# A change to a kernel

A Trainium2 kernel in raw Bass. Each change is traced through the code before it is run; then its result is given, and at the end why.

## The inputs

From the reference program:

~~~python
kernel_name = 'mk_seq_preln_d1_jaxref_r8_30cbd6'
_drawn_inputs = setup_inputs
def setup_inputs(seed: int=0):
    np.random.seed(seed)
    _w = jnp.asarray
    def _L0_attn_setup():
        import jax, jax.numpy as jnp
        import numpy as np
        DIM = 128
        B, N = (8, 512)
        EPS = 1e-06
        key = jax.random.key(seed)
        k1, k2, k3, k4 = jax.random.split(key, 4)
        x = jax.random.normal(k1, (B, N, DIM), dtype=jnp.float32)
        s = 1.0 / np.sqrt(DIM)
        W_qkv = jax.random.uniform(k2, (3 * DIM, DIM), jnp.float32, -s, s)
        W_out = jax.random.uniform(k3, (DIM, DIM), jnp.float32, -s, s)
        b_out = jax.random.uniform(k4, (DIM,), jnp.float32, -s, s)
        return {'x': x, 'W_qkv': W_qkv, 'W_out': W_out, 'b_out': b_out}
    _L0_attn_in = _L0_attn_setup()
    def _L0_ffn_setup():
        import math
        import jax, jax.numpy as jnp
        from jax import lax
        import numpy as np
        E = 16
        K = 2
        CF = 1.25
        key = jax.random.key(seed)
        k0, k1, k2, k3, k4 = jax.random.split(key, 5)
        B, S, D, H = (2, 256, 128, 128)
        scale = 0.02
        return {'x': jax.random.normal(k0, (B, S, D), dtype=jnp.float32), 'router_w': jax.random.normal(k1, (D, E), dtype=jnp.float32) * scale, 'gate_w': jax.random.normal(k2, (E, D, H), dtype=jnp.float32) * scale, 'up_w': jax.random.normal(k3, (E, D, H), dtype=jnp.float32) * scale, 'down_w': jax.random.normal(k4, (E, H, D), dtype=jnp.float32) * scale}
    _L0_ffn_in = _L0_ffn_setup()
    _d = {'L0_attn_x': _L0_attn_in['x'], 'L0_attn_W_qkv': _L0_attn_in['W_qkv'], 'L0_attn_W_out': _L0_attn_in['W_out'], 'L0_attn_b_out': _L0_attn_in['b_out'], 'L0_ffn_router_w': _L0_ffn_in['router_w'], 'L0_ffn_gate_w': _L0_ffn_in['gate_w'], 'L0_ffn_up_w': _L0_ffn_in['up_w'], 'L0_ffn_down_w': _L0_ffn_in['down_w']}
    _x0 = _d['L0_attn_x']
    _d['L0_attn_x'] = jax.random.normal(jax.random.fold_in(jax.random.key(seed), 1), (16, 256, 128), dtype=_x0.dtype)
    del _x0
    return _d
def setup_inputs(seed=0):
    import zlib
    import numpy as np
    out = dict(_drawn_inputs(seed))
    spreads = {}
    factors = {'L0_ffn_router_w': 8.0, 'L0_ffn_gate_w': 8.0, 'L0_ffn_up_w': 8.0, 'L0_ffn_down_w': 8.0}
    for name, (base, spread) in spreads.items():
        noise = np.random.default_rng([zlib.crc32(name.encode()), seed]).standard_normal(out[name].shape)
        drawn = base * np.exp(spread * noise) if base else spread * noise
        out[name] = jnp.asarray(drawn.astype(out[name].dtype))
    for name, factor in factors.items():
        out[name] = (out[name] * factor).astype(out[name].dtype)
    return out
~~~

## The kernel

This version passes the check below. Parts that the changes do not touch are left out, as marked.

~~~python
import concourse.bass as bass
from concourse import mybir
from concourse.alu_op_type import AluOpType as ALU
from contextlib import ExitStack
BLK = 128
def sizes(tokens, experts, choices):
    cap = -(-tokens * choices * 5 // (experts * 4))
    pitch = 2 * tokens
    rows = experts * pitch + BLK
    return cap, pitch, rows
def linear_attention_moe(nc, x, w_qkv, w_out, b_out, router_w, gate_w, up_w, down_w,
                         xbuf, y2, out):
# ... lines 13 to 16 left out
    P = 128
    NB, N, D = x.shape
    TB = N // P
    NT = NB * TB
    E = router_w.shape[1]
    K = 2
    NTOK = NB * N
    CAP, PITCH, _ = sizes(NTOK, E, K)
    SPARE = E * PITCH
    LEV = NTOK // BLK
# ... lines 27 to 32 stand in the diff
    PAIRS = U // 2
    STATIC = K * NTOK // BLK // U
    MINTURNS = STATIC + 1
    MAXN = K * NTOK // BLK + E
    XR, YR, WR = 8, 16, 8
# ... lines 38 to 57 stand in the diff
        ident = sb("ident", [P, P])
        tri_f = sb("tri_f", [P, P])
        before = sb("before", [P, P], BF16)
        ones_bf = sb("ones_bf", [P, P], BF16)
        ln_eps = sb("ln_eps", [P, 1])
        warm = sb("warm", [P, 1])
        tok_i = sb("tok_i", [P, NT], I32)
# ... lines 65 to 69 left out
        base_bf = sb("base_bf", [P, TB, E], BF16)
        base_e = sb("base_e", [P, E])
        step_i = sb("step_i", [P, LEV], I32)
        step_f = sb("step_f", [P, LEV])
# ... lines 74 to 86 stand in the diff
        wraw = sb("wraw", [P, NT, K])
        under = sb("under", [P, HALF, K, E])
        kept = sb("kept", [P, NT, K])
        wts = sb("wts", [P, NT, K])
        st1 = sb("st1", [P, NT, 6])
# ... lines 92 to 112 stand in the diff
        active = sb("active", [P, LEV, E])
        ones_l = sb("ones_l", [P, LEV * E])
        cum = sb("cum", [P, LEV * E])
        rowv = sb("rowv", [P, LEV * E])
# ... lines 117 to 128 left out
        ye = sb("ye", [P, YR, D])
        dst = sb("dst", [P, YR], U32)
        yg = sb("yg", [P, NT, K, D])
        d_w, d_bias, d_ew = sem("d_w"), sem("d_bias"), sem("d_ew")
# ... lines 133 to 139 stand in the diff
        t_names = ("cnt_ps tail active cum blocks turns rowv match rowp rows_ps rows eblk tables "
                   "z ez esum rsum wraw rank_ps under kept wts").split()
        T = {n: sem("t_" + n) for n in t_names}
        d_tail = sem("d_tail")
# ... lines 144 to 148 left out
        d_yg = [sem(f"d_yg{g}") for g in range(NT // G)]
        f_sum, f_out = sem("f_sum"), sem("f_out")
        p_mul, p_sum, p_out = sem("p_mul"), sem("p_sum"), sem("p_out")
        d_out = sem("d_out")
        def need(eng, s, n):
            if n > 0:
                eng.wait_ge(s, n)
        block = ctx.enter_context(nc.Block())
# ... lines 157 to 172 stand in the diff
                at, engines=[eng.engine], min_val=0, max_val=last,
                skip_runtime_bounds_check_because="DVE makes the table from the experts' numbers and PITCH")[1]
        def turns_of(eng):
            return eng.value_load(turns_i[0:1, 0:1], min_val=0, max_val=-(-MAXN // U) - MINTURNS) + MINTURNS
# ... lines 177 to 189 left out
                step([(divmod(m - k, PAIRS) if 0 <= m - k < PAIRS * STATIC else None) for k in range(3)])
            with eng.Fori(STATIC, turns) as i:
                for m in range(PAIRS + 2):
                    step([((i, m - k) if 0 <= m - k < PAIRS else None) for k in range(3)])
# ... lines 194 to 208 stand in the diff
            sp.wait_ge(c_tail, 3)
            sp.dma_start(xbuf[SPARE:SPARE + BLK, :], tailrows[:, :]).then_inc(d_tail, 16)
            sp.wait_ge(T["tail"], 1)
            _, rows = nc.values_load_multi_w_load_instructions(
                tail_i[0:1, 0:E], engines=[sp.engine], min_val=0, max_val=SPARE - BLK,
                skip_runtime_bounds_check_because="an expert keeps NTOK rows at most of its PITCH")
            for r in rows:
                sp.dma_start(xbuf[bass.ds(r, BLK), :], tailrows[:, :]).then_inc(d_tail, 16)
            sp.wait_ge(T["rows"], 1)
            turns = turns_of(sp)
            first_rows = table_of(sp, row_i, 0, SPARE)
            sp.wait_ge(d_tail, 16 * (E + 1))
            sp.wait_ge(d_sc, 16 * NT * K)
            def load_turn(i, rows):
                for u in range(U):
                    if u % 2 == 0 and (not isinstance(i, int) or i > 0):
                        sp.wait_ge(B["xeT_ps"], pairs_to(sp, i, u // 2 + 1 - PAIRS))
                        held(sp, i)
                        sp.wait_ge(B["dst"], pairs_to(sp, i, u // 2 + 1 - PAIRS))
                        held(sp, i)
                    v = slot_of(i, u, XR)
                    sp.dma_start(xe[:, v, :], xbuf[bass.ds(rows[u], BLK), :]).then_inc(d_xe[v], 16)
            load_turn(0, first_rows)
            for i in range(1, STATIC):
                load_turn(i, table_of(sp, row_i, i, SPARE))
            with sp.Fori(STATIC, turns) as i:
                load_turn(i, table_of(sp, row_i, i, SPARE))
            sp.wait_ge(y_all, 1)
            for g in range(0, NT // G, 2):
                sp.dma_start(yg[:, G * g:G * g + G, :, :], y2_t[:, G * g:G * g + G, :, :]).then_inc(d_yg[g], 16)
# ... lines 239 to 245 stand in the diff
            nc.gpsimd.memset(zeros[:, :], 0.0).then_inc(c_pool, 1)
            nc.gpsimd.memset(ident[:, :], 0.0).then_inc(c_pool, 1)
            nc.gpsimd.memset(tri_f[:, :], 1.0).then_inc(c_pool, 1)
            nc.gpsimd.memset(tailrows[:, :], 0.0).then_inc(c_pool, 1)
            pool.wait_ge(c_pool, 4)
            nc.gpsimd.affine_select(out=ident[:, :], in_=ident[:, :], compare_op=ALU.not_equal, fill=1.0,
# ... lines 252 to 256 left out
            nc.gpsimd.iota(tok_i[:, :], pattern=[[K * P, NT]], base=0, channel_multiplier=K).then_inc(c_pool, 1)
# ... lines 258 to 261 left out
            nc.gpsimd.memset(tailrows[:, TOKEN:TOKEN + 1], float(K * NTOK)).then_inc(c_tail, 1)
            pool.wait_ge(c_tail, 2)
            pool.sem_inc(c_tail, 1)
# ... lines 265 to 270 stand in the diff
                    t, col = TB * g + c // K, (TB * g) * K + c
                    nc.gpsimd.indirect_dma_start(
                        out=xbuf, out_offset=bass.IndirectOffsetOnAxis(ap=slots[:, col:col + 1], axis=0),
                        in_=xf[:, t, :], in_offset=None,
                        bounds_check=last_row, oob_is_err=False).then_inc(d_sc, 16)
            for g in range(NB):
# ... lines 277 to 297 left out
                else:
                    pool.wait_ge(d_ye[v], 16 * (STATIC * U // YR))
            pool.sem_inc(y_all, 1)
# ... lines 301 to 373 stand in the diff
            turns = turns_of(act)
            def xeT_copy(i, p):
                act.wait_ge(B["xeT_ps"], pairs_to(act, i, p + 1))
                held(act, i)
                nc.scalar.activation(xeT[:, p % 2, :], banks[p % 2][:, 0:2 * P], ACT.Copy).then_inc(B["xeT"], 1)
            def silu(i, p):
                act.wait_ge(B["gu_ps"], pairs_to(act, i, p + 1))
                held(act, i)
                nc.scalar.activation(sg[:, p % 2, :], banks[2 + p % 2][:, 0:2 * P], ACT.Silu).then_inc(B["sg"], 1)
            def y_copy(i, p):
# ... lines 384 to 391 left out
                nc.scalar.activation(ye[:, v:v + 2, :], banks[4 + p % 2][:, 0:2 * D].rearrange("p (b d) -> p b d", b=2),
                                     ACT.Copy).then_inc(B["ye"], 1)
            def step(now):
                for stage, pair in zip((xeT_copy, silu, y_copy), now):
                    if pair is not None:
                        stage(*pair)
            in_turns(act, turns, step)
            act.wait_ge(y_all, 1)
            for g in range(1, NT // G, 2):
                act.dma_start(yg[:, G * g:G * g + G, :, :], y2_t[:, G * g:G * g + G, :, :]).then_inc(d_yg[g], 16)
            for j in range(NT):
                if of_pool(j):
                    act.wait_ge(d_yg[j // G], 16)
                    for k in range(K):
                        ins = nc.scalar.activation(yg[:, j, k, :], yg[:, j, k, :], ACT.Copy, scale=wts[:, j, k:k + 1])
                    ins.then_inc(p_mul, 1)
        @block.vector
        def _(dve):
            nc.vector.memset(ln_eps[:, :], LN_EPS).then_inc(c_dve, 1)
            nc.vector.memset(ones_bf[:, :], 1.0).then_inc(c_dve, 1)
            nc.vector.memset(vsb[:, :, :, 0], 1.0).then_inc(c_dve, 1)
            nc.vector.memset(seen[:, 0, :, :], 0.0).then_inc(c_dve, 1)
            nc.vector.memset(ew_sb[:, E, :], 0.0).then_inc(c_dve, 1)
            nc.vector.memset(ones_l[:, :], 1.0).then_inc(c_dve, 1)
            dve.wait_ge(c_pool, 12)
            nc.vector.tensor_copy(before[:, :], tri_f[:, :]).then_inc(c_dve, 1)
            nc.vector.tensor_copy(iota_e[:, :], iota_i[:, :]).then_inc(c_dve, 1)
            nc.vector.tensor_copy(base_bf[:, :, :], base_i[:, :, :]).then_inc(c_dve, 1)
            nc.vector.tensor_copy(base_e[:, :], base_i[:, 0, :]).then_inc(c_dve, 1)
            nc.vector.tensor_copy(xf[:, :, TOKEN], tok_i[:, :]).then_inc(c_dve, 1)
# ... lines 422 to 461 stand in the diff
            def zz_of(q):
                dve.wait_ge(S["den"], q + 1)
                nc.vector.reciprocal(zz[:, q % R, :], den[:, q % R, :]).then_inc(S["zz"], 1)
            def x1_of(q):
                dve.wait_ge(S["zz"], q + 1)
                dve.wait_ge(S["xb"], q + 1)
                for j in range(TB):
                    t = TB * q + j
                    ins = nc.vector.scalar_tensor_tensor(out=xa[:, t, :], in0=attention_sums(q)[:, j, 1:], scalar=zz[:, q % R, j:j + 1],
                                                         in1=xa[:, t, :], op0=ALU.mult, op1=ALU.add)
                ins.then_inc(S["x1"], 1)
# ... lines 473 to 479 stand in the diff
                for j in range(TB):
                    ins = nc.vector.bn_aggr(mv2[:, q % R, j, :], st2[:, q % R, j, :])
# ... lines 482 to 498 stand in the diff
                nc.vector.tensor_tensor(oh[:, tiles(q), :, :], iota_e[:, :].unsqueeze(1).unsqueeze(1).to_broadcast([P, TB, K, E]),
                                        tix[:, q % R, :, 0:K].unsqueeze(3).to_broadcast([P, TB, K, E]),
                                        ALU.is_equal).then_inc(S["oh"], 1)
            def tag_of(q):
                nc.vector.tensor_copy(xf[:, tiles(q), FIRST], tix[:, q % R, :, 0]).then_inc(S["tag"], 1)
            def seen_first(q):
                dve.wait_ge(S["oh"], q + 1)
                need(dve, S["s2"], q)
                nc.vector.tensor_tensor(seen[:, TB * q + 1, :, :], seen[:, TB * q, :, :], oh[:, TB * q, :, :], ALU.add).then_inc(S["s1"], 1)
            def seen_second(q):
                dve.wait_ge(S["s1"], q + 1)
                nc.vector.tensor_tensor(seen[:, TB * q + 2, :, :], seen[:, TB * q + 1, :, :], oh[:, TB * q + 1, :, :],
                                        ALU.add).then_inc(S["s2"], 1)
            def sel_of(q):
                dve.wait_ge(S["rank"], q + 1)
                rows = banks[7][:, 0:TB * E].rearrange("p (t e) -> p t e", t=TB)
                nc.vector.tensor_tensor(sel[:, q % R, :, :, :], rows.unsqueeze(2).to_broadcast([P, TB, K, E]), oh[:, tiles(q), :, :],
                                        ALU.mult).then_inc(S["sel"], 1)
            def slots_of(q):
                dve.wait_ge(S["sel"], q + 1)
# ... lines 519 to 535 stand in the diff
            cnt = banks[6][:, 0:E]
            nc.vector.tensor_tensor(tail_i[:, :], cnt, base_e[:, :], ALU.add).then_inc(T["tail"], 1)
            nc.vector.tensor_tensor(active[:, :, :], cnt.unsqueeze(1).to_broadcast([P, LEV, E]),
                                    step_f[:, :].unsqueeze(2).to_broadcast([P, LEV, E]), ALU.is_gt).then_inc(T["active"], 1)
            dve.wait_ge(T["active"], 1)
            nc.vector.tensor_tensor_scan(cum[:, :], ones_l[:, :], active[:, :, :].rearrange("p b e -> p (b e)"), 0.0,
                                         ALU.mult, ALU.add).then_inc(T["cum"], 1)
            nc.vector.tensor_tensor(lev(rowv), active[:, :, :], rowc[:, :, :], ALU.mult).then_inc(T["rowv"], 1)
# ... lines 544 to 546 left out
            nc.vector.scalar_tensor_tensor(out=match[:, :], in0=cum[:, :], scalar=place1[:, 0:1], in1=rowv[:, :],
                                           op0=ALU.is_equal, op1=ALU.mult).then_inc(T["match"], 1)
            dve.wait_ge(T["blocks"], 1)
# ... lines 550 to 556 stand in the diff
            nc.vector.tensor_scalar(eblk_i[:, :], banks[7][:, 0:P], float(SPARE), 1.0 / PITCH, ALU.add, ALU.mult).then_inc(T["eblk"], 1)
# ... lines 558 to 563 stand in the diff
            def weights_and_targets(i, p):
                if p == 0:
                    experts.clear()
# ... lines 567 to 574 left out
                for u in (2 * p, 2 * p + 1):
# ... lines 576 to 583 left out
                    ins = nc.vector.tensor_scalar(dst[:, w:w + 1], xe[:, r, FIRST:FIRST + 1], of_block, xe[:, r, TOKEN:TOKEN + 1],
                                                  ALU.not_equal, ALU.add)
                ins.then_inc(B["dst"], 1)
            def hidden(i, p):
                dve.wait_ge(B["sg"], pairs_to(dve, i, p + 1))
                held(dve, i)
                nc.vector.tensor_tensor(hT[:, p % 2, :], sg[:, p % 2, :], banks[2 + p % 2][:, 2 * P:4 * P], ALU.mult).then_inc(B["hT"], 1)
            def sums_of_choices():
                dve.wait_ge(T["ez"], 1)
                nc.vector.reduce_sum(esum[:, :], ez[:, :, 0:E], AX).then_inc(T["esum"], 1)
# ... lines 594 to 596 left out
            def raw_weights():
                dve.wait_ge(T["rsum"], 1)
                nc.vector.tensor_tensor(wraw[:, :, :], ez[:, :, E:E + K], rsum[:, :].unsqueeze(2).to_broadcast([P, NT, K]),
                                        ALU.mult).then_inc(T["wraw"], 1)
            def under_capacity(h):
                need(dve, T["kept"], h)
                dve.wait_ge(T["rank_ps"], h + 1)
                ranks = banks[6 + h][:, 0:HALF * K * E].rearrange("p (t k e) -> p t k e", t=HALF, k=K)
                nc.vector.scalar_tensor_tensor(out=under[:, :, :, :], in0=ranks, scalar=float(CAP),
                                               in1=oh[:, h * HALF:(h + 1) * HALF, :, :], op0=ALU.is_lt,
                                               op1=ALU.mult).then_inc(T["under"], 1)
# ... lines 608 to 610 left out
            def weights():
                dve.wait_ge(T["wraw"], 1)
                dve.wait_ge(T["kept"], 2)
                nc.vector.tensor_tensor(wts[:, :, :], wraw[:, :, :], kept[:, :, :], ALU.mult).then_inc(T["wts"], 1)
# ... lines 615 to 639 left out
            mine = [j for j in range(NT) if not of_pool(j)]
            dve.wait_ge(T["wts"], 1)
            for n in range(0, len(mine), 2):
                for j in mine[n:n + 2]:
                    dve.wait_ge(d_yg[j // G], 16)
# ... lines 645 to 649 left out
        def _(pe):
            mm = nc.tensor.matmul
            pe.wait_ge(c_pool, 1)
# ... lines 653 to 665 stand in the diff
                ins.then_inc(S[name], 1)
# ... lines 667 to 709 stand in the diff
                r = banks[7][:, 0:TB * E].rearrange("p (t e) -> p t e", t=TB)
                mm(r, ones_bf[0:1, :], base_bf[0:1, :, :], start=True, stop=False)
                for k in range(K):
                    mm(r, ones_bf[:, :], seen[:, tiles(q), k, :], start=False, stop=False)
# ... lines 714 to 722 stand in the diff
            ins.then_inc(T["cnt_ps"], 1)
            pe.wait_ge(S["sel"], NB)
            pe.wait_ge(T["rowp"], 1)
            mm(banks[7][:, 0:P], rowp[:, 0:1].to_broadcast([P, P]), ident[:, :], start=True, stop=True).then_inc(T["rows_ps"], 1)
            pe.wait_ge(S["x1"], NB)
            def ranks_by_choice(h):
# ... lines 729 to 732 left out
                r = banks[6 + h][:, 0:HALF * K * E]
                t = slice(h * HALF, (h + 1) * HALF)
                mm(r, before[:, :], oh[:, t, :, :].rearrange("p t k e -> p (t k e)"), start=True, stop=False)
                mm(r, ones_bf[:, :], seen[:, t, :, :].rearrange("p t k e -> p (t k e)"), start=False, stop=True).then_inc(T["rank_ps"], 1)
# ... lines 737 to 739 left out
            def transposed(i, p):
# ... lines 741 to 747 left out
                for u in (0, 1):
                    v = slot_of(i, 2 * p + u, XR)
                    ins = nc.tensor.transpose(banks[p % 2][:, u * P:(u + 1) * P], xe[:, v, 0:D], ident[:, :])
                ins.then_inc(B["xeT_ps"], 1)
            def gate_up(i, p):
# ... lines 753 to 759 left out
                for u in (0, 1):
                    for c in range(2):
                        ins = mm(banks[2 + p % 2][:, (2 * c + u) * P:(2 * c + u + 1) * P],
# ... lines 763 to 765 left out
            def down(i, p):
# ... lines 767 to 771 left out
                for u in (0, 1):
                    ins = mm(banks[4 + p % 2][:, u * D:(u + 1) * D], hT[:, p % 2, u * P:(u + 1) * P],
                             ew[:, slot_of(i, 2 * p + u, WR), 2 * D:], start=True, stop=True)
                ins.then_inc(B["y_ps"], 1)
            def step(now):
                for stage, pair in zip((transposed, gate_up, down), now):
                    if pair is not None:
                        stage(*pair)
# ... lines 780 to 784 left out
def kernel(**inputs):
# ... lines 786 to 796 left out
    D = inputs['L0_attn_x'].shape[-1]
    E, K = inputs['L0_ffn_router_w'].shape[1], 2
    T = inputs['L0_attn_x'].shape[0] * inputs['L0_attn_x'].shape[1]
    _, _, rows = sizes(T, E, K)
    xbuf = nc.dram_tensor("expert_rows", (rows, D + 2), f32).ap()
    y2 = nc.dram_tensor("expert_results", (K * T, D), f32).ap()
# ... lines 803 to 806 left out
~~~

## The check

Each version is built for the chip and then run in the instruction-level simulator with its race detector on. The run must end, and the outputs must be finite and agree with the reference within bounds. A version can fail by a data race, a semaphore race, a deadlock, NaN or inf, wrong values, a read of memory that it has not written, or a refusal by the build. The simulator fills memory that was never written with NaN and refuses most reads of bytes that still belong to an earlier tile.

## Change 1, to the kernel above

~~~diff
--- before.py
+++ after.py
@@ -27,6 +27,9 @@
     W = D + 2
     FIRST, TOKEN = D, D + 1
     R = 4
+    XNR = 8
+    DE = D + E
+    KVC = 2 * D + 2 * E
     ATT_EPS, LN_EPS = 1e-6, 1e-5
     WAKE = 10
     U = 8
@@ -38,20 +41,23 @@
     HALF = NT // 2
     G = 4
     CHUNKS = (0, 1, 4, 10, 16)
-    EARLY_STATS = {0: (2, 3, 4), 1: (5, 6, 7, 8, 9), 2: (10, 11, 12), 3: (13, 14, 15)}
-    LOGS = {0: 1, 2: 2, 4: 3}
-    OFFSETS = {0: 1, 3: 2, 5: 3}
+    GROUPS = (0, 1, 4, 7, 10, 13, 16)
     with ExitStack() as ctx:
         def sb(name, shape, dt=F32):
             return ctx.enter_context(nc.sbuf_tensor(name, shape, dt))
         def sem(name):
             return ctx.enter_context(nc.semaphore(name))
-        banks = [ctx.enter_context(nc.psum_tensor(f"bank{i}", [P, 512], F32)) for i in range(8)]
+        bank0 = ctx.enter_context(nc.psum_tensor("bank0", [P, 512], F32))
+        kvb = ctx.enter_context(nc.psum_tensor("bank12", [P, TB, 512], F32))
+        banks = [bank0, kvb[:, 0, :], kvb[:, 1, :]]
+        banks += [ctx.enter_context(nc.psum_tensor(f"bank{i}", [P, 512], F32)) for i in range(3, 8)]
         wqkv_sb = sb("wqkv_sb", [P, 3, D])
         wout_sb = sb("wout_sb", [P, D])
-        wall = sb("wall", [P, 3, D])
-        woT = sb("woT", [P, D])
-        bias_bc = sb("bias_bc", [P, D])
+        wall = sb("wall", [P, D + KVC])
+        woT = sb("woT", [P, DE])
+        bias_bc = sb("bias_bc", [P, DE])
+        bias_col = sb("bias_col", [P, 1])
+        center = sb("center", [P, P])
         rw_sb = sb("rw_sb", [P, E])
         ew_sb = sb("ew_sb", [P, E + 1, 3 * D])
         zeros = sb("zeros", [P, D])
@@ -74,13 +80,13 @@
         rowc_i = sb("rowc_i", [P, LEV, E], I32)
         rowc = sb("rowc", [P, LEV, E])
         tailrows = sb("tailrows", [P, W])
-        xs = sb("xs", [P, NT, D])
-        xa = sb("xa", [P, NT, D])
+        xs = sb("xs", [P, NT, DE])
+        xa = sb("xa", [P, NT, DE])
         xf = sb("xf", [P, NT, W])
         slots = sb("slots", [P, NT * K], U32)
         oh = sb("oh", [P, NT, K, E], BF16)
         seen = sb("seen", [P, NT + 1, K, E], BF16)
-        lgt = sb("lgt", [P, NT, E + 8])
+        top8 = sb("top8", [P, NT, 8])
         ez = sb("ez", [P, NT, E + K])
         esum = sb("esum", [P, NT])
         rsum = sb("rsum", [P, NT])
@@ -92,21 +98,21 @@
         mv1 = sb("mv1", [P, NT, 2])
         lv1 = sb("lv1", [P, NT])
         rs1 = sb("rs1", [P, NT])
+        sd1 = sb("sd1", [P, NT])
         nb1 = sb("nb1", [P, NT])
         st2 = sb("st2", [P, R, TB, 6])
         mv2 = sb("mv2", [P, R, TB, 2])
         lv2 = sb("lv2", [P, R, TB])
-        rs2 = sb("rs2", [P, R, TB])
+        rs2 = sb("rs2", [P, NT])
         nb2 = sb("nb2", [P, R, TB])
-        xn = sb("xn", [P, R, TB, D])
+        xn = sb("xn", [P, XNR, TB, D])
         xnT = sb("xnT", [P, R, N])
         ksb = sb("ksb", [P, R, TB, D])
         qsb = sb("qsb", [P, R, N])
-        vsb = sb("vsb", [P, R, TB, D + 1])
-        ms = sb("ms", [P, R, D + 1])
+        vsb = sb("vsb", [P, R, TB, DE + 1])
+        ms = sb("ms", [P, R, DE + 1])
         den = sb("den", [P, R, TB])
         zz = sb("zz", [P, R, TB])
-        xfT = sb("xfT", [P, R, N])
         tix = sb("tix", [P, R, TB, 8], U32)
         sel = sb("sel", [P, R, TB, K, E])
         tail_i = sb("tail_i", [P, E], I32)
@@ -133,7 +139,7 @@
         d_x = [sem(f"d_x{i}") for i in range(4)]
         c_pool, c_dve, c_tail = sem("c_pool"), sem("c_dve"), sem("c_tail")
         c_w, c_wc = sem("c_w"), sem("c_wc")
-        names = ("st1 ag1 ln1 rs1 nb1 xb xn T cT KV Q k v q M ms O den zz x1 st2 ag2 ln2 rs2 nb2 xf T2 cT2 R lg mx ix oh tag "
+        names = ("st1 ag1 ln1 rs1 sd1 nb1 xb xn T cT KV Q k v lx q M ms O den zz x1 st2 ag2 ln2 rs2 nb2 xf mx ix oh tag "
                  "s1 s2 rank sel slots").split()
         S = {n: sem("a_" + n) for n in names}
         d_sc = sem("d_sc")
@@ -157,16 +163,14 @@
         x_t = x.rearrange("b (t p) d -> p (b t) d", p=P)
         y2_t = y2.rearrange("(t p k) d -> p t k d", p=P, k=K)
         out_t = out.rearrange("b (t p) d -> p (b t) d", p=P)
-        def run(steps, order):
-            for s in steps:
-                for stage, lag in order:
-                    if 0 <= s - lag < NB:
-                        stage(s - lag)
-        STEPS = range(0, NB + 5)
+        def at(stage, q):
+            if 0 <= q < NB:
+                stage(q)
+        STEPS = range(0, NB + 2)
         def tiles(q):
             return slice(TB * q, TB * q + TB)
-        def chunk_of(q):
-            return next(c for c in range(4) if q < CHUNKS[c + 1])
+        def group_of(q):
+            return next(c for c in range(len(GROUPS) - 1) if q < GROUPS[c + 1])
         def table_of(eng, tab, i, last):
             at = tab[0:1, U * i:U * i + U] if isinstance(i, int) else tab[0:1, bass.ds(U * i, U)]
             return nc.values_load_multi_w_load_instructions(
@@ -194,15 +198,15 @@
         def of_pool(j):
             return j % G == G - 1
         def add_choice(k, j, signal):
-            nc.vector.scalar_tensor_tensor(out=xa[:, j, :], in0=yg[:, j, k, :], scalar=wts[:, j, k:k + 1], in1=xa[:, j, :],
+            nc.vector.scalar_tensor_tensor(out=xa[:, j, 0:D], in0=yg[:, j, k, :], scalar=wts[:, j, k:k + 1], in1=xa[:, j, 0:D],
                                            op0=ALU.mult, op1=ALU.add).then_inc(signal, 1)
         @block.sync
         def _(sp):
             for c in range(4):
-                at = slice(TB * CHUNKS[c], TB * CHUNKS[c + 1])
-                sp.dma_start(xs[:, at, :], x_t[:, at, :]).then_inc(d_x[c], 16)
+                some = slice(TB * CHUNKS[c], TB * CHUNKS[c + 1])
+                sp.dma_start(xs[:, some, 0:D], x_t[:, some, :]).then_inc(d_x[c], 16)
                 if c == 0:
-                    sp.dma_start(bias_bc[:, :], b_out.rearrange("(a d) -> a d", a=1).to_broadcast([P, D])).then_inc(d_bias, 16)
+                    sp.dma_start(bias_bc[:, 0:D], b_out.rearrange("(a d) -> a d", a=1).to_broadcast([P, D])).then_inc(d_bias, 16)
             sp.dma_start(ew_sb[:, 0:E, 0:D], gate_w.rearrange("e d h -> d e h")).then_inc(d_ew, 16)
             sp.dma_start(ew_sb[:, 0:E, D:2 * D], up_w.rearrange("e d h -> d e h")).then_inc(d_ew, 16)
             sp.dma_start(ew_sb[:, 0:E, 2 * D:], down_w.rearrange("e h d -> h e d")).then_inc(d_ew, 16)
@@ -239,7 +243,7 @@
             for g in range(NT // G):
                 sp.wait_ge(f_out, (G - 1) * (g + 1))
                 sp.wait_ge(p_out, g + 1)
-                sp.dma_start(out_t[:, G * g:G * g + G, :], xa[:, G * g:G * g + G, :]).then_inc(d_out, 16)
+                sp.dma_start(out_t[:, G * g:G * g + G, :], xa[:, G * g:G * g + G, 0:D]).then_inc(d_out, 16)
             sp.wait_ge(d_out, 16 * (NT // G))
         @block.gpsimd
         def _(pool):
@@ -265,6 +269,7 @@
             last_row = pool.to_reg(SPARE - 1)
             last_result = pool.to_reg(K * NTOK - 1)
             def scatter_rows(g):
+                pool.wait_ge(S["xf"], g + 1)
                 pool.wait_ge(S["tag"], g + 1)
                 pool.wait_ge(S["slots"], g + 1)
                 for c in range(TB * K):
@@ -301,73 +306,98 @@
             mine = [j for j in range(NT) if of_pool(j)]
             for n, j in enumerate(mine):
                 pool.wait_ge(p_mul, n + 1)
-                nc.gpsimd.tensor_tensor(xa[:, j, :], yg[:, j, 0, :], xa[:, j, :], ALU.add).then_inc(p_sum, 1)
+                nc.gpsimd.tensor_tensor(xa[:, j, 0:D], yg[:, j, 0, :], xa[:, j, 0:D], ALU.add).then_inc(p_sum, 1)
                 pool.wait_ge(p_sum, n + 1)
-                nc.gpsimd.tensor_tensor(xa[:, j, :], yg[:, j, 1, :], xa[:, j, :], ALU.add).then_inc(p_out, 1)
+                nc.gpsimd.tensor_tensor(xa[:, j, 0:D], yg[:, j, 1, :], xa[:, j, 0:D], ALU.add).then_inc(p_out, 1)
         @block.scalar
         def _(act):
+            act.dma_start(rw_sb[:, :], router_w).then_inc(d_w, 16)
             act.dma_start(wqkv_sb[:, :, :], w_qkv.rearrange("(c p) d -> p c d", p=P)).then_inc(d_w, 16)
             act.dma_start(wout_sb[:, :], w_out).then_inc(d_w, 16)
-            act.dma_start(rw_sb[:, :], router_w).then_inc(d_w, 16)
+            act.dma_start(bias_col[:, :], b_out.rearrange("(p a) -> p a", a=1)).then_inc(d_w, 16)
             nc.scalar.preload_act_table_set("natural_log_exp_and_others")
-            act.wait_ge(c_dve, 11)
+            act.wait_ge(c_dve, 1)
             def first_deviations(c):
-                at = slice(TB * CHUNKS[c], TB * CHUNKS[c + 1])
-                act.wait_ge(S["ag1"], CHUNKS[c + 1])
-                nc.scalar.activation(lv1[:, at], mv1[:, at, 1], ACT.Ln, bias=ln_eps[:, :]).then_inc(S["ln1"], 1)
+                some = slice(TB * GROUPS[c], TB * GROUPS[c + 1])
+                act.wait_ge(S["ag1"], GROUPS[c + 1])
+                nc.scalar.activation(lv1[:, some], mv1[:, some, 1], ACT.Ln, bias=ln_eps[:, :]).then_inc(S["ln1"], 1)
                 act.wait_ge(S["ln1"], c + 1)
-                nc.scalar.activation(rs1[:, at], lv1[:, at], ACT.Exp, scale=-0.5).then_inc(S["rs1"], 1)
+                nc.scalar.activation(rs1[:, some], lv1[:, some], ACT.Exp, scale=-0.5).then_inc(S["rs1"], 1)
+                nc.scalar.activation(sd1[:, some], lv1[:, some], ACT.Exp, scale=0.5).then_inc(S["sd1"], 1)
             def cast(name, src, q, dst_ap, psum):
                 act.wait_ge(S[src], q + 1)
                 nc.scalar.activation(dst_ap, psum, ACT.Copy).then_inc(S[name], 1)
             def xn_of(q):
-                act.wait_ge(S["nb1"], chunk_of(q) + 1)
-                need(act, S["T"], q - R + 1)
+                act.wait_ge(S["nb1"], group_of(q) + 1)
+                need(act, S["T"], q - XNR + 1)
                 for j in range(TB):
                     t = TB * q + j
-                    ins = nc.scalar.activation(xn[:, q % R, j, :], xs[:, t, :], ACT.Identity,
+                    ins = nc.scalar.activation(xn[:, q % XNR, j, :], xs[:, t, 0:D], ACT.Identity,
                                                bias=nb1[:, t:t + 1], scale=rs1[:, t:t + 1])
                 ins.then_inc(S["xn"], 1)
             def xnT_copy(q):
                 cast("cT", "T", q, xnT[:, q % R, :], banks[0][:, 0:N])
-            def more_deviations(q):
-                if q in LOGS:
-                    first_deviations(LOGS[q])
             def v_copy(q):
-                act.wait_ge(S["k"], q + 1)
-                nc.scalar.activation(vsb[:, q % R, :, 1:], banks[2][:, :].rearrange("p (t c d) -> p t c d", t=TB, c=2)[:, :, 1, :],
-                                     ACT.Copy).then_inc(S["v"], 1)
+                need(act, S["M"], q - R + 1)
+                cast("v", "KV", q, vsb[:, q % R, :, 1:], kvb[:, :, D:D + DE])
+            def x_logits(q):
+                act.wait_ge(S["sd1"], group_of(q) + 1)
+                for j in range(TB):
+                    t = TB * q + j
+                    ins = nc.scalar.activation(xs[:, t, D:], kvb[:, j, D + DE:KVC], ACT.Copy, scale=sd1[:, t:t + 1])
+                ins.then_inc(S["lx"], 1)
             def m_copy(q):
-                cast("ms", "M", q, ms[:, q % R, :], banks[4][:, 0:D + 1])
+                cast("ms", "M", q, ms[:, q % R, :], banks[4][:, 0:DE + 1])
             def log_of(q):
                 act.wait_ge(S["ag2"], q + 1)
                 nc.scalar.activation(lv2[:, q % R, :], mv2[:, q % R, :, 1], ACT.Ln, bias=ln_eps[:, :]).then_inc(S["ln2"], 1)
             def deviations_of(q):
                 act.wait_ge(S["ln2"], q + 1)
-                nc.scalar.activation(rs2[:, q % R, :], lv2[:, q % R, :], ACT.Exp, scale=-0.5).then_inc(S["rs2"], 1)
+                nc.scalar.activation(rs2[:, tiles(q)], lv2[:, q % R, :], ACT.Exp, scale=-0.5).then_inc(S["rs2"], 1)
             def xf_of(q):
                 act.wait_ge(S["nb2"], q + 1)
                 for j in range(TB):
                     t = TB * q + j
-                    ins = nc.scalar.activation(xf[:, t, 0:D], xa[:, t, :], ACT.Identity,
-                                               bias=nb2[:, q % R, j:j + 1], scale=rs2[:, q % R, j:j + 1])
+                    ins = nc.scalar.activation(xf[:, t, 0:D], xa[:, t, 0:D], ACT.Identity,
+                                               bias=nb2[:, q % R, j:j + 1], scale=rs2[:, t:t + 1])
                 ins.then_inc(S["xf"], 1)
-            def xfT_copy(q):
-                cast("cT2", "T2", q, xfT[:, q % R, :], banks[1][:, 0:N])
-            def logits_copy(q):
-                cast("lg", "R", q, lgt[:, tiles(q), 0:E], banks[6][:, 0:TB * E].rearrange("p (t e) -> p t e", t=TB))
+            LOGS = {(0, "cT"): 1, (1, "rs2"): 2, (5, "v"): 3, (6, "ln2"): 4, (7, "ln2"): 5}
+            AHEAD = {(0, "lx"): 1, (0, "ms"): 2, (2, "lx"): 3, (2, "xf"): 4, (3, "rs2"): 5, (5, "cT"): 6, (6, "cT"): 7, (7, "xf"): 8,
+                     (8, "lx"): 9, (8, "ms"): 10, (9, "xf"): 11, (10, "cT"): 12, (11, "ln2"): 13, (13, "cT"): 14, (14, "rs2"): 15}
+            def in_between(s, after):
+                if (s, after) in LOGS:
+                    first_deviations(LOGS[s, after])
+                if (s, after) in AHEAD:
+                    xn_of(AHEAD[s, after])
             first_deviations(0)
+            xn_of(0)
             act.wait_ge(c_w, 1)
-            nc.scalar.activation(woT[:, :], banks[7][:, 2 * D:3 * D], ACT.Copy).then_inc(c_wc, 1)
-            nc.scalar.activation(wall[:, 0:2, :], banks[7][:, 0:2 * D].rearrange("p (c d) -> p c d", c=2), ACT.Copy).then_inc(c_wc, 1)
-            run([0], [(xn_of, 0)])
+            nc.scalar.activation(wall[:, D + 2 * D + E:], banks[6][:, 0:E], ACT.Copy).then_inc(c_wc, 1)
+            nc.scalar.activation(woT[:, 0:D], banks[7][:, 2 * D:3 * D], ACT.Copy).then_inc(c_wc, 1)
+            nc.scalar.activation(wall[:, 0:2 * D], banks[7][:, 0:2 * D], ACT.Copy).then_inc(c_wc, 1)
             act.wait_ge(c_w, 2)
-            nc.scalar.activation(wall[:, 2, :], banks[6][:, 0:D], ACT.Copy).then_inc(c_wc, 1)
-            order = [(m_copy, 1), (logits_copy, 3), (log_of, 2), (xnT_copy, 0), (more_deviations, 0), (deviations_of, 2), (xf_of, 2),
-                     (v_copy, 0), (xfT_copy, 2)]
-            run([0], order)
-            run(STEPS[1:], [(xn_of, 0)] + order)
-            act.wait_ge(T["z"], 1)
+            nc.scalar.activation(woT[:, D:], banks[6][:, E:2 * E], ACT.Copy).then_inc(c_wc, 1)
+            nc.scalar.activation(bias_bc[:, D:], banks[6][:, 2 * E:3 * E], ACT.Copy).then_inc(c_wc, 1)
+            xnT_copy(0)
+            act.wait_ge(c_w, 3)
+            nc.scalar.activation(wall[:, 2 * D:2 * D + DE], banks[5][:, 0:DE], ACT.Copy).then_inc(c_wc, 1)
+            for s in STEPS:
+                at(v_copy, s - 1)
+                in_between(s, "v")
+                if s > 0:
+                    at(xnT_copy, s)
+                in_between(s, "cT")
+                at(x_logits, s - 1)
+                in_between(s, "lx")
+                at(log_of, s - 2)
+                in_between(s, "ln2")
+                at(deviations_of, s - 2)
+                in_between(s, "rs2")
+                at(m_copy, s - 1)
+                in_between(s, "ms")
+                at(xf_of, s - 2)
+                in_between(s, "xf")
+            act.wait_ge(T["z"], 2)
             nc.scalar.activation(ez[:, :, :], ez[:, :, :], ACT.Exp).then_inc(T["ez"], 1)
             nc.scalar.activation(warm[:, :], ln_eps[:, :], ACT.Silu)
             act.wait_ge(T["tables"], 1)
@@ -422,40 +452,40 @@
             nc.vector.tensor_copy(place1[:, :], part_i[:, :]).then_inc(c_dve, 1)
             nc.vector.tensor_copy(step_f[:, :], step_i[:, :]).then_inc(c_dve, 1)
             nc.vector.tensor_copy(rowc[:, :, :], rowc_i[:, :, :]).then_inc(c_dve, 1)
-            dve.wait_ge(c_dve, 14)
+            nc.vector.tensor_scalar(center[:, :], ident[:, :], -1.0 / D, None, ALU.add).then_inc(c_dve, 1)
+            dve.wait_ge(c_dve, 15)
             def first_moments(q):
                 if q in CHUNKS:
                     dve.wait_ge(d_x[CHUNKS.index(q)], 16)
                 for t in range(TB * q, TB * q + TB):
-                    ins = nc.vector.bn_stats(st1[:, t, :], xs[:, t, :])
+                    ins = nc.vector.bn_stats(st1[:, t, :], xs[:, t, 0:D])
                 ins.then_inc(S["st1"], 1)
                 dve.wait_ge(S["st1"], q + 1)
                 for t in range(TB * q, TB * q + TB):
                     ins = nc.vector.bn_aggr(mv1[:, t, :], st1[:, t, :])
                 ins.then_inc(S["ag1"], 1)
             def first_offsets(c):
-                at = slice(TB * CHUNKS[c], TB * CHUNKS[c + 1])
+                some = slice(TB * GROUPS[c], TB * GROUPS[c + 1])
                 dve.wait_ge(S["rs1"], c + 1)
-                nc.vector.scalar_tensor_tensor(out=nb1[:, at], in0=mv1[:, at, 0], scalar=-1.0, in1=rs1[:, at],
+                nc.vector.scalar_tensor_tensor(out=nb1[:, some], in0=mv1[:, some, 0], scalar=-1.0, in1=rs1[:, some],
                                                op0=ALU.mult, op1=ALU.mult).then_inc(S["nb1"], 1)
             def add_bias(q):
                 if q == 0:
                     dve.wait_ge(d_bias, 16)
-                if q in CHUNKS:
-                    dve.wait_ge(d_x[CHUNKS.index(q)], 16)
+                    dve.wait_ge(c_wc, 5)
+                dve.wait_ge(S["lx"], q + 1)
                 nc.vector.tensor_tensor(xa[:, tiles(q), :], xs[:, tiles(q), :],
-                                        bias_bc[:, :].unsqueeze(1).to_broadcast([P, TB, D]), ALU.add).then_inc(S["xb"], 1)
+                                        bias_bc[:, :].unsqueeze(1).to_broadcast([P, TB, DE]), ALU.add).then_inc(S["xb"], 1)
             def k_of(q):
                 dve.wait_ge(S["KV"], q + 1)
                 need(dve, S["M"], q - R + 1)
-                kps = banks[2][:, :].rearrange("p (t c d) -> p t c d", t=TB, c=2)[:, :, 0, :]
-                nc.vector.tensor_scalar(ksb[:, q % R, :, :], kps, 0.0, ATT_EPS, ALU.max, ALU.add).then_inc(S["k"], 1)
+                nc.vector.tensor_scalar(ksb[:, q % R, :, :], kvb[:, :, 0:D], 0.0, ATT_EPS, ALU.max, ALU.add).then_inc(S["k"], 1)
             def q_of(q):
                 dve.wait_ge(S["Q"], q + 1)
                 need(dve, S["O"], q - R + 1)
                 nc.vector.tensor_scalar(qsb[:, q % R, :], banks[3][:, 0:N], 0.0, ATT_EPS, ALU.max, ALU.add).then_inc(S["q"], 1)
             def attention_sums(q):
-                return banks[5][:, 0:TB * (D + 1)].rearrange("p (t d) -> p t d", t=TB)
+                return banks[5][:, 0:TB * (DE + 1)].rearrange("p (t d) -> p t d", t=TB)
             def den_of(q):
                 dve.wait_ge(S["O"], q + 1)
                 nc.vector.tensor_scalar(den[:, q % R, :], attention_sums(q)[:, :, 0], ATT_EPS, None, ALU.add).then_inc(S["den"], 1)
@@ -473,7 +503,7 @@
             def st2_of(q):
                 dve.wait_ge(S["x1"], q + 1)
                 for j in range(TB):
-                    ins = nc.vector.bn_stats(st2[:, q % R, j, :], xa[:, TB * q + j, :])
+                    ins = nc.vector.bn_stats(st2[:, q % R, j, :], xa[:, TB * q + j, 0:D])
                 ins.then_inc(S["st2"], 1)
             def ag2_of(q):
                 dve.wait_ge(S["st2"], q + 1)
@@ -482,17 +512,17 @@
                 ins.then_inc(S["ag2"], 1)
             def nb2_of(q):
                 dve.wait_ge(S["rs2"], q + 1)
-                nc.vector.scalar_tensor_tensor(out=nb2[:, q % R, :], in0=mv2[:, q % R, :, 0], scalar=-1.0, in1=rs2[:, q % R, :],
+                nc.vector.scalar_tensor_tensor(out=nb2[:, q % R, :], in0=mv2[:, q % R, :, 0], scalar=-1.0, in1=rs2[:, tiles(q)],
                                                op0=ALU.mult, op1=ALU.mult).then_inc(S["nb2"], 1)
             def top_of(q):
-                dve.wait_ge(S["lg"], q + 1)
+                dve.wait_ge(S["x1"], q + 1)
                 for t in range(TB * q, TB * q + TB):
-                    ins = nc.vector.max(lgt[:, t, E:E + 8], lgt[:, t, 0:E])
+                    ins = nc.vector.max(top8[:, t, :], xa[:, t, D:])
                 ins.then_inc(S["mx"], 1)
             def index_of(q):
                 dve.wait_ge(S["mx"], q + 1)
                 for j in range(TB):
-                    ins = nc.vector.max_index(tix[:, q % R, j, :], lgt[:, TB * q + j, E:E + 8], lgt[:, TB * q + j, 0:E])
+                    ins = nc.vector.max_index(tix[:, q % R, j, :], top8[:, TB * q + j, :], xa[:, TB * q + j, D:])
                 ins.then_inc(S["ix"], 1)
             def onehot_of(q):
                 dve.wait_ge(S["ix"], q + 1)
@@ -519,17 +549,44 @@
                 with nc.allow_low_precision(reason="one row number below 2**24 and zeros: the sum is a whole number"):
                     nc.vector.reduce_sum(slots[:, TB * K * q:TB * K * (q + 1)],
                                          sel[:, q % R, :, :, :].rearrange("p t k e -> p (t k) e"), AX).then_inc(S["slots"], 1)
+            STATS = {(0, "den"): (1, 2), (0, "x1"): (3,), (0, "s1"): (4,), (1, "den"): (5,), (1, "x1"): (6,), (1, "st2"): (7,), (1, "ix"): (8,),
+                     (3, "den"): (9,), (3, "s1"): (10,), (4, "den"): (11,), (4, "slots"): (12,), (6, "den"): (13,), (6, "s1"): (14,),
+                     (7, "x1"): (15,)}
+            OFFSETS = {(0, "q"): 1, (1, "xb"): 2, (5, "ix"): 3, (8, "ix"): 4, (8, "sel"): 5}
+            def in_between(s, after):
+                for q in STATS.get((s, after), ()):
+                    first_moments(q)
+                if (s, after) in OFFSETS:
+                    first_offsets(OFFSETS[s, after])
             first_moments(0)
-            first_moments(1)
             first_offsets(0)
-            order = [(st2_of, 2), (slots_of, 4), (ag2_of, 2), (top_of, 3), (index_of, 3), (nb2_of, 2), (den_of, 1), (onehot_of, 3),
-                     (tag_of, 3), (zz_of, 1), (seen_first, 3), (seen_second, 3), (add_bias, 0), (k_of, 0), (q_of, 0), (x1_of, 1), (sel_of, 3)]
             for s in STEPS:
-                for q in EARLY_STATS.get(s, ()):
-                    first_moments(q)
-                if s in OFFSETS:
-                    first_offsets(OFFSETS[s])
-                run([s], order)
+                at(den_of, s - 2)
+                in_between(s, "den")
+                at(zz_of, s - 2)
+                at(x1_of, s - 2)
+                in_between(s, "x1")
+                at(k_of, s - 1)
+                at(st2_of, s - 2)
+                in_between(s, "st2")
+                at(top_of, s - 2)
+                at(ag2_of, s - 2)
+                at(index_of, s - 2)
+                in_between(s, "ix")
+                at(onehot_of, s - 2)
+                at(seen_first, s - 2)
+                in_between(s, "s1")
+                at(nb2_of, s - 2)
+                at(add_bias, s - 1)
+                in_between(s, "xb")
+                at(q_of, s)
+                in_between(s, "q")
+                at(sel_of, s - 2)
+                in_between(s, "sel")
+                at(tag_of, s - 2)
+                at(seen_second, s - 2)
+                at(slots_of, s - 2)
+                in_between(s, "slots")
             def lev(t):
                 return t[:, :].rearrange("p (b e) -> p b e", b=LEV)
             dve.wait_ge(T["cnt_ps"], 1)
@@ -550,7 +607,8 @@
             nc.vector.tensor_scalar(turns_i[:, :], blocks[:, :], 1.0 / U, 0.5 - 0.5 / U - MINTURNS, ALU.mult, ALU.add).then_inc(T["turns"], 1)
             dve.wait_ge(T["match"], 1)
             nc.vector.reduce_sum(rowp[:, :], match[:, :], AX).then_inc(T["rowp"], 1)
-            nc.vector.tensor_tensor(ez[:, :, :], lgt[:, :, 0:E + K], lgt[:, :, E:E + 1].to_broadcast([P, NT, E + K]),
+            nc.vector.tensor_tensor(ez[:, :, 0:E], xa[:, :, D:], top8[:, :, 0:1].to_broadcast([P, NT, E]), ALU.subtract)
+            nc.vector.tensor_tensor(ez[:, :, E:], top8[:, :, 0:K], top8[:, :, 0:1].to_broadcast([P, NT, K]),
                                     ALU.subtract).then_inc(T["z"], 1)
             dve.wait_ge(T["rows_ps"], 1)
             nc.vector.tensor_scalar(row_i[:, :], banks[7][0:1, 0:P], float(SPARE), None, ALU.add).then_inc(T["rows"], 1)
@@ -558,6 +616,8 @@
             dve.wait_ge(T["eblk"], 1)
             dve.wait_ge(T["turns"], 1)
             nc.vector.tensor_copy(eblk[:, :], eblk_i[:, :]).then_inc(T["tables"], 1)
+            dve.wait_ge(T["z"], 1)
+            nc.vector.tensor_tensor(ez[:, :, :], ez[:, :, :], rs2[:, :].unsqueeze(2).to_broadcast([P, NT, E + K]), ALU.mult).then_inc(T["z"], 1)
             dve.wait_ge(T["tables"], 1)
             turns = turns_of(dve)
             dve.wait_ge(d_ew, 48)
@@ -653,13 +713,15 @@
             for _ in range(WAKE):
                 mm(banks[5][:, 0:D], zeros[:, :], zeros[:, :], start=True, stop=True)
             pe.wait_ge(c_pool, 12)
-            pe.wait_ge(d_w, 48)
+            pe.wait_ge(d_w, 64)
+            pe.wait_ge(c_dve, 15)
+            mm(banks[6][:, 0:E], center[:, :], rw_sb[:, :], start=True, stop=True)
             nc.tensor.transpose(banks[7][:, 2 * D:3 * D], wout_sb[:, :], ident[:, :])
             nc.tensor.transpose(banks[7][:, D:2 * D], wqkv_sb[:, 1, :], ident[:, :])
             nc.tensor.transpose(banks[7][:, 0:D], wqkv_sb[:, 0, :], ident[:, :]).then_inc(c_w, 1)
             pe.wait_ge(c_wc, 1)
-            mm(banks[6][:, 0:D], wqkv_sb[:, 2, :], woT[:, :], start=True, stop=True).then_inc(c_w, 1)
-            pe.wait_ge(c_dve, 14)
+            mm(banks[6][:, E:2 * E], wout_sb[:, :], wall[:, 3 * D + E:], start=True, stop=True)
+            mm(banks[6][:, 2 * E:3 * E], bias_col[:, 0:1].to_broadcast([P, P]), wall[:, 3 * D + E:], start=True, stop=True).then_inc(c_w, 1)
             def transposes(bank, src, name):
                 for j in range(TB):
                     ins = nc.tensor.transpose(banks[bank][:, j * P:(j + 1) * P], src(j), ident[:, :])
@@ -667,43 +729,35 @@
             def xn_transposed(q):
                 pe.wait_ge(S["xn"], q + 1)
                 need(pe, S["cT"], q)
-                transposes(0, lambda j: xn[:, q % R, j, :], "T")
+                transposes(0, lambda j: xn[:, q % XNR, j, :], "T")
             def kv_of(q):
                 if q == 0:
-                    pe.wait_ge(c_wc, 3)
-                pe.wait_ge(S["cT"], q + 1)
+                    pe.wait_ge(c_wc, 6)
+                need(pe, S["k"], q)
                 need(pe, S["v"], q)
-                for j in range(TB):
-                    ins = mm(banks[2][:, j * 2 * D:(j + 1) * 2 * D], xnT[:, q % R, j * P:(j + 1) * P],
-                             wall[:, 1:3, :].rearrange("p c d -> p (c d)"), start=True, stop=True)
+                need(pe, S["lx"], q)
+                for j in range(TB):
+                    ins = mm(kvb[:, j, 0:KVC], xnT[:, q % R, j * P:(j + 1) * P], wall[:, D:], start=True, stop=True)
                 ins.then_inc(S["KV"], 1)
             def q_of(q):
+                pe.wait_ge(S["cT"], q + 1)
                 need(pe, S["q"], q)
-                mm(banks[3][:, 0:N], wall[:, 0, :], xnT[:, q % R, :], start=True, stop=True).then_inc(S["Q"], 1)
+                mm(banks[3][:, 0:N], wall[:, 0:D], xnT[:, q % R, :], start=True, stop=True).then_inc(S["Q"], 1)
             def m_of(q):
+                pe.wait_ge(S["k"], q + 1)
                 pe.wait_ge(S["v"], q + 1)
                 need(pe, S["ms"], q)
                 for j in range(TB):
-                    ins = mm(banks[4][:, 0:D + 1], ksb[:, q % R, j, :], vsb[:, q % R, j, :], start=(j == 0), stop=(j == TB - 1))
+                    ins = mm(banks[4][:, 0:DE + 1], ksb[:, q % R, j, :], vsb[:, q % R, j, :], start=(j == 0), stop=(j == TB - 1))
                 ins.then_inc(S["M"], 1)
             def o_of(q):
                 pe.wait_ge(S["ms"], q + 1)
                 pe.wait_ge(S["q"], q + 1)
                 need(pe, S["x1"], q)
                 for j in range(TB):
-                    ins = mm(banks[5][:, j * (D + 1):(j + 1) * (D + 1)], qsb[:, q % R, j * P:(j + 1) * P], ms[:, q % R, :],
+                    ins = mm(banks[5][:, j * (DE + 1):(j + 1) * (DE + 1)], qsb[:, q % R, j * P:(j + 1) * P], ms[:, q % R, :],
                              start=True, stop=True)
                 ins.then_inc(S["O"], 1)
-            def xf_transposed(q):
-                pe.wait_ge(S["xf"], q + 1)
-                need(pe, S["cT2"], q)
-                transposes(1, lambda j: xf[:, TB * q + j, 0:D], "T2")
-            def logits_of(q):
-                pe.wait_ge(S["cT2"], q + 1)
-                need(pe, S["lg"], q)
-                for j in range(TB):
-                    ins = mm(banks[6][:, j * E:(j + 1) * E], xfT[:, q % R, j * P:(j + 1) * P], rw_sb[:, :], start=True, stop=True)
-                ins.then_inc(S["R"], 1)
             def rank_of(q):
                 pe.wait_ge(S["s1"], q + 1)
                 need(pe, S["sel"], q)
@@ -714,9 +768,18 @@
                 for k in range(K):
                     ins = mm(r, before[:, :], oh[:, tiles(q), k, :], start=False, stop=(k == K - 1))
                 ins.then_inc(S["rank"], 1)
-            run(STEPS, [(logits_of, 3), (xn_transposed, 0), (o_of, 1), (kv_of, 0), (q_of, 0), (xf_transposed, 2), (rank_of, 3),
-                        (m_of, 0)])
-            pe.wait_ge(S["lg"], NB)
+            xn_transposed(0)
+            pe.wait_ge(c_wc, 4)
+            mm(banks[5][:, 0:DE], wqkv_sb[:, 2, :], woT[:, :], start=True, stop=True).then_inc(c_w, 1)
+            for s in STEPS:
+                if s > 0:
+                    at(xn_transposed, s)
+                at(m_of, s - 1)
+                at(q_of, s)
+                at(rank_of, s - 2)
+                at(o_of, s - 1)
+                at(kv_of, s)
+            pe.wait_ge(S["lx"], NB)
             pe.wait_ge(S["s2"], NB)
             for k in range(K):
                 ins = mm(banks[6][:, 0:E], ones_bf[:, :], seen[:, NT, k, :], start=(k == 0), stop=(k == K - 1))
~~~

### Trace

1. Hunks in order.
- Constants: `XNR = 8`, `DE = 144`, `KVC = 288`; `GROUPS` replaces the old schedule tables.
- PSUM: `kvb` is [P, 2, 512] over banks 1 and 2; `banks[1]` and `banks[2]` become its slices.
- SBUF: `wall` [P, 416], `woT` and `bias_bc` [P, 144], new `bias_col`, `center`, `sd1`, `top8`; `xs`, `xa` widen to 144; `rs2` becomes [P, NT]; `xn` has 8 slots; `xfT`, `lgt` go.
- Semaphores: `sd1`, `lx` added; `T2 cT2 R lg` removed.
- Helpers `at`, `group_of`; `STEPS` is 0..17.
- SP: loads and stores use `0:D`. Pool: `scatter_rows` gains the `xf` wait.
- ACT: four `d_w` DMAs, six `c_wc` copies, new `v_copy`, `x_logits`, new order.
- DVE: `center`, `add_bias`, `k_of`, top-k from `xa[:, t, D:]`, new order, `ez` in three instructions.
- PE: new weight products, `kv_of` into `kvb`, new order.

2. Counts. ACT issues four DMAs on `d_w`, 64 in all, matching `pe.wait_ge(d_w, 64)`. `c_dve`: six memsets, five copies, three copies and `center` give 15. `c_w` is raised after the transposes (1), the bank 6 products (2) and the bank 5 product (3). `c_wc` is raised six times: 1 `wall[:, 400:]`, 2 `woT[:, 0:D]`, 3 `wall[:, 0:256]`, 4 `woT[:, D:]`, 5 `bias_bc[:, D:]`, 6 `wall[:, 256:400]`. PE waits on 1 before reading `wall[:, 400:]`, on 4 before reading `woT`, on 6 in `kv_of(0)`. Each of `c_w`, `c_wc` has one incrementing engine. `T["z"]` reaches 2 and ACT waits for 2.

3. Setup banks. PE rewrites bank 6 (columns 16:48) only after `c_wc >= 1`, the copy of columns 0:16. ACT reads those columns after `c_w >= 2`. Bank 7 is read by copies 2 and 3; `rank_of(0)` comes after `kv_of(0)`, behind `c_wc >= 6`. Bank 5 is read by copy 6 and next written by `o_of(0)`, also behind `kv_of(0)`. The PE's `q_of(0)` reads `wall[:, 0:D]` behind `c_wc >= 4`. No overlap among these.

4. Shapes. `wall[:, D:]` is 288 wide and the output `kvb[:, j, 0:288]` lies inside one bank. Columns 0:128 are k, 128:272 are v and its logits, 272:288 the logits of xn. Bank 5 holds 2 × 145 = 290 columns, bank 4 holds 145. `scalar_tensor_tensor` in `x1_of` has 144 columns on all three operands. SBUF growth: `xs` and `xa` add 2 KiB each, `xn` 4 KiB, `xfT` frees 4 KiB, `lgt` to `top8` frees 2 KiB; small.

5. Readers of `kvb`. Question: can two engines touch banks 1 and 2 at once? Before the change, `v_copy` began with `act.wait_ge(S["k"], q + 1)`, so ACT read the KV bank only after DVE's `k_of` had completed. The diff removes that line. The new `v_copy(q)` waits on `need(act, S["M"], q - R + 1)` and, through `cast`, on `S["KV"] >= q + 1`. DVE's `k_of(q)` waits on `S["KV"] >= q + 1` and the same `M` count. Both read all 128 partitions of both banks: DVE `kvb[:, :, 0:D]`, ACT `kvb[:, :, D:D + DE]`.

6. First trip, q = 0, step 1. ACT's first stage is `v_copy(0)`: the `M` need is 0 − 4 + 1 < 0, so only `KV >= 1` holds it. ACT's earlier waits on DVE are `ag1` and `nb1` counts from step 0, none later than `k_of(0)`. DVE at step 1 runs `first_moments(5)`, `first_moments(6)`, then `k_of(0)`, held by `KV >= 1` only; its earlier waits on ACT are `rs1` counts from step 0. Nothing orders the two reads. `x_logits(0)` then reads `kvb[:, j, 272:288]` after `xnT_copy(1)`, which waits on `T >= 2`; `xn_transposed(1)` stands before `m_of(0)` in the PE order and so carries no `k` wait. That read is unordered with `k_of(0)` too. Middle trip q = 8: both wait on `KV >= 9`, `M >= 5`, same picture; q = 15 likewise. The Trainium skill, "PSUM — Partial Sum Buffer", states that two different engines on one bank × quadrant collide, a ScalarE read against a VectorE read included, even on disjoint columns. The added `pe.wait_ge(S["k"], q + 1)` in `m_of` protects the PE's read of `ksb`, and `need(pe, S["k"], q)` in `kv_of` protects the PE's write of `kvb`; neither protects the two readers from each other. This is an unordered PSUM bank access on every q.

7. PE overwrite of `kvb`. `kv_of(q)` needs `k`, `v`, `lx` ≥ q, covering all three readers of q − 1. Its removed `cT` wait now stands in `q_of(q)`, issued earlier in the same step.

8. Deadlock, step 0 and 1. ACT step 0: `xnT_copy(0)`, copy 6, `first_deviations(1)` needs `ag1 >= 4`; DVE gives moments 0 to 4 in step 0 with no ACT wait beyond `rs1 >= 1`. DVE `q_of(0)` needs PE `q_of(0)`, which needs `cT >= 1`, given. `first_offsets(1)` follows and releases `xn_of(1)`. Step 1: `first_deviations(2)` needs `ag1 >= 7`, given by moments 5, 6 ahead of `k_of(0)`. DVE `add_bias(0)` needs `lx >= 1`, which ACT gives before `first_deviations(2)`. `first_offsets(2)` at (1, "xb") precedes `xn_of(4)` at (2, "xf").

9. Later groups. `first_deviations(3)` at (5, "v") needs `ag1 >= 10`, moment 9 at DVE step 3; `first_offsets(3)` at (5, "ix") precedes `xn_of(7)` at (6, "cT"). `first_offsets(4)` at (8, "ix") releases `xn_of(10)` at (8, "ms"); it needs only `ag2_of(6)` and `k_of(7)` before it, whose sources come from earlier steps. `first_deviations(5)` at (7, "ln2") needs moment 15 at (7, "x1"), reached early in DVE step 7. Every `xn_of(s)` is issued at ACT step ≤ s − 1. In the steady step, DVE `q_of(s)` needs PE `m_of(s − 1)` passed, which needs `k_of(s − 1)` (earlier on DVE) and `v_copy(s − 1)` (first on ACT). `rank_of(s − 2)` needs `seen_first(s − 2)`, ahead of `sel_of`. No cycle appears.

10. Other new reads. `xs[:, t, D:]` is written by `x_logits` and read by `add_bias` behind `lx`. `bias_bc[:, D:]` is read behind `c_wc >= 5`. `scatter_rows` reads `xf` behind the new `xf` wait. `ez` products read `rs2`, all seen through `nb2_of(15)`. Centering the router weight makes rs2 × (x1 · centered weight) equal the logits of the normalized row, and rs2 > 0 keeps the top-k order. `x_logits` restores (x − mean) · weight through `sd1`, equal to x · centered weight, so the values hold.

11. Weighing. Counts, shapes, values and progress close. The one fault found is step 6: ACT's `v_copy` and `x_logits` and DVE's `k_of` read banks 1 and 2 with no semaphore between them, from q = 0 on, on every schedule, after the line that ordered them was removed. The forecast is a PSUM bank conflict reported as a data race; a pass would need the detector to allow two unordered readers of one bank.

Verdict before the run: it fails with a data race (chance of passing: 25 in 100).

### Result

The version failed with a data race.

~~~text
PsumBankConflict: PSUM bank conflict (core 0): Activation READ(bank12) and the earlier DVE READ(bank12) both use PSUM bank 1, partitions 0-31, and nothing orders them: the earlier instruction is DVE instruction #47 and engine Activation is only synchronized with DVE instructions through #38.
Prior Instruction I-1959 : DVE TensorScalarPtr wait:S[a_KV]>=1 out=[dt.float32@ksb_set:[[1024, 128], [1, 256]]] in=[dt.float32@bank12_set:[[1024, 128], [512, 2], [1, 128]], 0, 0.000001] op0=AluOpType.max reverse0=False op1=AluOpType.add reverse1=False apply_transpose=False is_tensor_scalar_addr=False is_scalar_tensor_tensor=False is_tensor_tensor_scan=False negate_second_output=False  update:S[a_k]++1
Current Instruction I-1206 : ACT Activation wait:S[a_KV]>=1 out=[dt.float32@vsb_set+1:[[1160, 128], [145, 2], [1, 144]]] in=[dt.float32@bank12_set+128:[[1024, 128], [512, 2], [1, 144]], 0, 1, 0] func=ActivationFunctionType.Copy  update:S[a_v]++1
~~~

## Trying a fix

Step 6 found this fault. The message's ACT read of `bank12`, update `a_v`, is `v_copy(0)`; DVE #47, update `a_k`, is `k_of(0)`, while ACT had seen DVE only through #38. Restoring the `k` wait in `v_copy` also orders `x_logits` behind it.

~~~diff
--- before.py
+++ after.py
@@ -339,4 +339,5 @@
                 cast("cT", "T", q, xnT[:, q % R, :], banks[0][:, 0:N])
             def v_copy(q):
+                act.wait_ge(S["k"], q + 1)
                 need(act, S["M"], q - R + 1)
                 cast("v", "KV", q, vsb[:, q % R, :, 1:], kvb[:, :, D:D + DE])
~~~

With `k >= q + 1` awaited, both ACT readers of `kvb` follow `k_of(q)`, and the `v` and `lx` needs in `kv_of` already hold the next DVE read back. The new risk is a deadlock: ahead of `k_of(s - 1)` DVE needs only ACT work of step s − 1 or earlier, and `first_offsets(3)` at (5, "ix") stands after `k_of(4)`, so no cycle appears. A second race or wrong values hidden so far weigh more. Chance of passing: 85 in 100.

The patched version passed the check.

The run confirms that the restored wait orders the readers: `v_copy` follows `k_of`, and `x_logits` follows it in ACT's order. It also shows that no deadlock follows; the patched version was not run on a chip. The patch cures the fault. It gives up the overlap of `v_copy(q)` with `k_of(q)` and puts back one removed line. Letting `k_of` wait on `lx` instead is another place, untried.

## Why change 1 failed

The rule is in the Trainium skill, "PSUM — Partial Sum Buffer": two engines on one bank × quadrant collide, read against read and disjoint columns included. A shared wait on the PE's product orders neither reader against the other. In the original kernel k and v also shared a bank, `banks[2]`, and `act.wait_ge(S["k"], q + 1)` in `v_copy` ordered them. On a chip, overlapping reads raise `PSUM_COLLISION` and mostly return wrong data, by that page (not run).

The trace in hindsight. Steps 5 and 6 decided it. Step 9 is false in one place: `first_offsets(4)` "needs only `ag2_of(6)` and `k_of(7)` before it"; `den_of(6)`, `zz_of(6)`, `x1_of(6)`, `st2_of(6)`, `top_of(6)` and `index_of(6)` also precede it in step 8, and it waits on `rs1` reaching 5. Step 6's list of ACT's earlier waits on DVE leaves out `c_dve >= 1`, and the first `ag1`, `nb1` and `rs1` counts come from before step 0; its conclusion stands. Step 8 says that DVE gives moments 0 to 4 in step 0, and it puts `xnT_copy(0)` and copy 6 in ACT's step 0; `first_moments(0)`, `xnT_copy(0)` and copy 6 all stand before the step loops, and its conclusion stands. The failing result settles step 11's doubt: the detector refuses two unordered readers of one bank. Step 11's progress claim leaves the expert loop, whose waits are partly left out, untraced; the patched version ran to its end.

To carry over. When a change repacks matmul outputs into PSUM banks or drops a wait ahead of a PSUM read, list for each bank every engine that reads it. Two engines that read the same bank in the same 32-partition quadrant need an order between them, or separate banks or quadrants; a shared wait on the producer and disjoint columns do not order them.
